# A change to a kernel

A Trainium2 kernel in raw Bass for eight cores. Each change is traced through the code before it is run; then its result is given, and at the end why.

## The inputs

From the reference program:

~~~python
kernel_name = 'mk_decoder_preln_d1_seqx_r4_e43b97'
~~~

The reference program's inputs, by name, type and shape, before any split over the cores:

~~~text
x: float32 [16, 112, 512]
ctx_2048: float32 [16, 375, 512]
mask_BxS2_ik0: int32 [16, 375]
L0_attn_Wq: float32 [512, 512]
L0_attn_Wk: float32 [512, 512]
L0_attn_Wv: float32 [512, 512]
L0_attn_Wo: float32 [512, 512]
L0_attn_Wdown: float32 [32, 32]
L0_attn_Wup: float32 [32, 32]
L0_xattn_Wq: float32 [512, 512]
L0_xattn_bq: float32 [512]
L0_xattn_Wk: float32 [512, 512]
L0_xattn_bk: float32 [512]
L0_xattn_Wv: float32 [512, 512]
L0_xattn_bv: float32 [512]
L0_xattn_Wo: float32 [512, 512]
L0_xattn_bo: float32 [512]
L0_xattn_ln_gamma: float32 [512]
L0_xattn_ln_beta: float32 [512]
L0_xattn_residual_scale: float32 []
L0_ffn_W1: float32 [2048, 512]
L0_ffn_W2: float32 [512, 2048]
L0_ffn_W3: float32 [2048, 512]
~~~

## The kernel

This version passes the check below. Parts that the changes do not touch are left out, as marked.

~~~python
# ... lines 1 to 3 stand in the diff
F32 = mybir.dt.float32
F32R = mybir.dt.float32r
I32 = mybir.dt.int32
ALU = mybir.AluOpType
ACT = mybir.ActivationFunctionType
AX_X = mybir.AxisListType.X
CORES = 8
B, T, D = 16, 112, 512
NB = B // CORES
S = 375
H, DH = 16, 32
F = 2048
P = 128
KC = D // P
HQ = P // DH
PT = NB * T
QT = HQ * T
KT = 3
KP = S // KT
SE = S + 1
EPS = 1e-5
SCALE = float(DH) ** -0.5
CLIP = 50.0
HC = 256
# ... lines 28 to 32 left out
UNITS = NB * KC
TS = 4
HSLOTS = 6
# ... lines 36 to 40 left out
HIDDEN_ORDER = [f for step, n in FFN_STEPS for f in ((2 * n, 2 * n + 1) if step == "turn" else (n,) if step == "up" else ())]
FFN_SPLITS = {("had", 1): "g0", ("had", 3): "g1", ("had", 7): "f6", ("had", 8): "f7", ("had", 12): "g2", ("had", 14): "g3"}
# ... lines 43 to 49 stand in the diff
STAGED = [n for n in SPLITS if n not in ("wv", "ctx0")]
def on_pool(name, half):
# ... lines 52 to 54 left out
def lo_count(name, half):
    done = [(n, h) for n in SPLITS for h in range(2) if on_pool(n, h) == on_pool(name, half)]
    return done.index((name, half)) + 1
def f32(ap):
    return ap.bitcast(F32)
def three_pass(pe, out, w, m, start, stop):
    pe.matmul(out, w[0], m[0], start=start, stop=False)
    pe.matmul(out, w[0], m[1], start=False, stop=False)
    return pe.matmul(out, w[1], m[0], start=False, stop=stop)
def both(pair, *index):
    return [part[index] for part in pair]
SEMS = ("zeroed kbd_zeroed consts_done w2_step rows_ready rsilu_done rhf_done turned ident_in diag_in had_in small_in wide_in bo_in "
# ... lines 67 to 83 stand in the diff
        x_in = [sem(f"x_in_{j}") for j in range(NB)]
        arrived = {(n, h): sem(f"in_{n}_{h}") for n in SPLITS for h in range(2)}
        slots = [[sb(f"slot{n}_{part}", [P, KC * D], F32R) for part in ("hi", "lo")] for n in range(6)]
        raw = [sb(f"raw{n}", [P, KC * D]) for n in range(2)]
        x = sb("x", [T, NB, D])
        xn_rows = sb("xn", [P, NB * D])
# ... lines 90 to 96 stand in the diff
        fold_q, fold_v = sb("fold_q", [P, P]), sb("fold_v", [P, P])
        gamma_beta = sb("gamma_beta", [P, 2 * D])
        gamma, beta = gamma_beta[0:T, 0:D], gamma_beta[0:T, D:2 * D]
        w2_diff = [gamma_beta[:], xn_rows[:]]
        bv = sb("bv", [KP, D])
        ones = sb("ones", [KP, T])
        eps, minus_half = sb("eps", [P, NB]), sb("minus_half", [P, NB])
        bq, bk = sb("bq", [P, KC]), sb("bk", [P, KC])
        mask, maskf, bound = sb("mask", [KP, NB * KT], I32), sb("maskf", [KP, NB * KT]), sb("bound", [KP, NB * KT])
# ... lines 106 to 108 left out
        yst, ymv, ysc = sb("yst", [T, NB, 6]), sb("ymv", [T, NB, 2]), sb("ysc", [T, NB, 4])
        mx, bias = sb("mx", [T, KC, HQ]), sb("bias", [T, KC, HQ])
        total, rtotal = sb("total", [T, 2, HQ]), sb("rtotal", [T, 2, HQ])
        fence = sb("fence", [1, 1])
        bank = [scope.enter_context(nc.psum_tensor(f"bank{n}", [P, 512], F32)) for n in range(8)]
        down_bd, up_bd, had_raw = work[:, 0:P], work[:, P:2 * P], work[:, 2 * P:3 * P]
        ctx0_raw, wv_raw = work[:, 2816:2816 + KC * S], work[:, 4608:4608 + KC * D]
        v = work[0:T, 0:NB * D].rearrange("t (j d) -> t j d", j=NB)
        qraw = work[:, 1024:1024 + KC * PT].rearrange("p (c n) -> p c n", c=KC)
# ... lines 118 to 142 stand in the diff
        def source(name):
            return {"wv": wv_raw, "ctx0": ctx0_raw}.get(name) if name in ("wv", "ctx0") else raw[STAGED.index(name) % 2][:]
        def halves(name, half):
            if name[:3] == "ctx":
                r = slice(2 * half, 2 * half + 2)
                src = source(name)[:, 0:KC * S].rearrange("p (c s) -> p c s", c=KC)[:, r]
                return [src] + [part[:, r, 0:S] for part in context(int(name[3]))]
            r = slice(half * KC * D // 2, (half + 1) * KC * D // 2)
            src = w2_diff[int(name[1]) % 2] if name[0] == "g" and half else source(name)[:, r]
            return [src] + [part[:, r] for part in slots[SLOT[name]]]
        def slot_free(eng, name):
# ... lines 154 to 160 stand in the diff
        GROUP_STEPS = 2 * (2 * 2 + 1)
        def hidden_source(f):
            return bank[6 + f % 2][:, 0:PT] if f < 2 * TS else fly[1][:, f]
        block = scope.enter_context(nc.Block())
        @block.sync
        def _(sp):
            def load(name):
                before = STAGED[STAGED.index(name) - 2] if name in STAGED[2:] else None
                for half in range(2):
                    if before and before[0] == "g" and half == 1:
                        sp.wait_ge(s["w2_step"], 2 * int(before[1]) + 2)
                    elif before:
                        for h in range(2) if before[:3] == "ctx" or name[:3] == "ctx" else (half,):
                            sp.wait_ge(s["pool_lo" if on_pool(before, h) else "split_lo"], lo_count(before, h))
# ... lines 175 to 180 stand in the diff
                    sp.dma_start(dst, dram[name][:, half * n:(half + 1) * n]).then_inc(arrived[name, half], 16)
            for j in range(NB):
                sp.dma_start(x[:, j], dram["x"][:, j]).then_inc(x_in[j], 16)
            sp.dma_start(ident[:], dram["ident"]).then_inc(s["ident_in"], 16)
            load("wk")
            load("wq")
            sp.wait_ge(s["zeroed"], 2)
            for g in range(HQ):
                r = slice(DH * g, DH * g + DH)
                sp.dma_start(down_bd[r, r], dram["wdown_t"]).then_inc(s["diag_in"], 16)
                sp.dma_start(up_bd[r, r], dram["wup"]).then_inc(s["diag_in"], 16)
# ... lines 192 to 211 left out
        def _(pool):
            inverted = [0]
            def inverse_deviation(r, rows_):
# ... lines 215 to 217 left out
                pool.tensor_tensor(veps[:, c], mv[:, c, 1], eps[0:T, c], ALU.add).then_inc(s["veps_done"], 1)
                pool.wait_ge(s["veps_done"], inverted[0])
                pool.tensor_tensor(rstd[:, c], veps[:, c], minus_half[0:T, c], ALU.pow).then_inc(s["rstd_done"], 1)
            def normalise(u):
# ... lines 222 to 235 stand in the diff
                                                   (ysc[:, j, 1:2], minus_half[0:T, 0:1], ALU.pow), (ysc[:, j, 2:3], rs[0:T], ALU.mult))):
                    if step:
                        pool.wait_ge(s["ysc_step"], 4 * j + step)
                    pool.tensor_tensor(ysc[:, j, step:step + 1], a, b, op).then_inc(s["ysc_step"], 1)
            def add_beta(j):
                pool.tensor_tensor(x[:, j], x[:, j], beta, ALU.add).then_inc(s["xb_done"], 1)
            def split_lo(name, parts=(0, 1)):
                pool.wait_ge(s["split_hi"], hi_count(name, 1))
                n = KC * D // 4
                r = slice(parts[0] * n, (parts[-1] + 1) * n)
                src, hi, lo = (a[:, r] for a in halves(name, 1))
                last = pool.tensor_tensor(lo, src, f32(hi), ALU.subtract)
                if parts[-1]:
                    last.then_inc(s["pool_lo"], 1)
# ... lines 250 to 265 left out
            pool.memset(ones[:], 1.0).then_inc(s["consts_done"], 1)
# ... lines 267 to 269 left out
            for part in bd:
                pool.memset(f32(part[:]), 0.0).then_inc(s["kbd_zeroed"], 1)
# ... lines 272 to 274 left out
            pool.wait_ge(s["wide_in"], 48)
            pool.wait_ge(s["xn_done"], 4)
# ... lines 277 to 287 stand in the diff
            delta_scale(1)
            split_lo("f3", (0,))
            inverse_deviation(2, (1,))
            split_lo("f3", (1,))
# ... lines 292 to 304 left out
        def _(pe):
# ... lines 306 to 308 left out
            def transpose_x(r, j, out):
                pe.wait_ge(s["xn_done"], NB * r + j + 1)
                for c in range(KC):
                    last = pe.transpose(out[:, c * T:(c + 1) * T], xn[:, j, c * P:(c + 1) * P], ident[0:T, 0:T])
                last.then_inc(s["xt_ready"], 1)
            def project(name, mts, out, ready, staged=False):
                w = weight(name)
                for o, mt in enumerate(mts):
                    for c in range(KC):
                        if staged and o == 0 and c % 2 == 0:
                            split_ready(name, c // 2)
                        last = three_pass(pe, out[:, o * PT:(o + 1) * PT], both(w, slice(None), c, slice(mt * P, (mt + 1) * P)),
# ... lines 321 to 328 left out
            def context_keys(n, mt):
                w, ctx, out = weight("xk"), context(n), bank[4 + mt % 2]
                for c in range(KC):
                    last = three_pass(pe, out[:, 0:SE], both(w, slice(None), c, slice(mt * P, (mt + 1) * P)),
                                      both(ctx, slice(None), c), c == 0, c == KC - 1)
                last.then_inc(s["ck_ready"], 1)
            def context_values(n, kt, out, parts=range(KC)):
                w, ctx = weight("xv"), context(n)
                for c in parts:
                    last = three_pass(pe, out[0:KP, :], both(ctx, slice(None), c, slice(kt * KP, (kt + 1) * KP)),
# ... lines 339 to 341 left out
            def scores(u):
                j, mt = u // KC, u % KC
# ... lines 344 to 347 left out
            def transpose_p(u):
                pe.wait_ge(s["norm_done"], u + 1)
                for h in range(HQ):
                    last = pe.transpose(bank[u % 4][0:T, h * T:(h + 1) * T], e[:, u % 2, h], ident[0:T, 0:T])
                last.then_inc(s["pt_ready"], 1)
            def attend(u):
                j, mt = u // KC, u % KC
                pe.wait_ge(s["pt_done"], u + 1)
                for h in range(HQ):
                    head = mt * HQ + h
                    last = pe.matmul(bank[6 + j][DH * h:DH * (h + 1), mt * T:(mt + 1) * T], v[:, j, head * DH:(head + 1) * DH],
                                     pt[:, u % 2, h * T:(h + 1) * T], start=True, stop=True)
                last.then_inc(s["av_ready"], 1)
            def fold_outputs(j):
                pe.wait_ge(s["oraw_done"], j + 1)
                pe.matmul(bank[6 + j][:, 0:QT], fold_v[:], oraw[:, j], start=True, stop=True).then_inc(s["of_ready"], 1)
# ... lines 364 to 405 stand in the diff
                    last.then_inc(s["y2_ready"], 1)
            def up_rows(j, c):
                i = TS * j + c
                if i >= 4:
                    pe.wait_ge(s["rhf_done"], i - 3)
                for which in range(2):
                    split_ready(f"f{c}", which)
                    w = chunk(c, which)
                    for kc in range(KC):
                        last = three_pass(pe, bank[i % 4][0:T, which * HC:(which + 1) * HC], both(xt, slice(None), kc, slice(j * T, (j + 1) * T)),
                                          both(w, slice(None), kc), kc == 0, kc == KC - 1)
                last.then_inc(s["rows_ready"], 1)
            def turn(c):
                for t in range(2):
# ... lines 420 to 422 left out
                    for j in range(NB):
                        pe.wait_ge(s["rhf_done"], TS * j + c + 1)
                        last = pe.transpose(bank[6 + f % 2][:, j * T:(j + 1) * T], rows_h[:, TS * j + c, t * P:(t + 1) * P], ident[0:T, 0:T])
# ... lines 426 to 448 left out
            def down(f):
# ... lines 450 to 454 left out
                for j in range(NB):
                    last = three_pass(pe, bank[6 + j][0:T, :], both(hid, slice(None), f, slice(j * T, (j + 1) * T)),
# ... lines 457 to 482 left out
            pe.wait_ge(s["kbd_lo_done"], KC)
            pe.wait_ge(s["qraw_done"], 2)
            for u in range(4):
                if u % 2 == 0:
                    pe.wait_ge(s["q_lo_done"], u // 2 + 1)
# ... lines 488 to 509 stand in the diff
                    pe.wait_ge(s["cv_done"], 1)
                    self_output(0, bank[4])
                attend(u)
                if u + 4 < UNITS:
                    scores(u + 4)
            pe.wait_ge(s["cv_done"], 2)
# ... lines 516 to 518 left out
            pe.wait_ge(s["x1_done"], 1)
# ... lines 520 to 526 left out
            pe.wait_ge(s["cv_done"], 4)
# ... lines 528 to 530 left out
            pe.wait_ge(s["pt_done"], UNITS)
            for mt in range(KC):
                if mt < 2:
# ... lines 534 to 565 stand in the diff
                if step == "rows":
                    up_rows(1, n)
                elif step == "turn":
# ... lines 569 to 576 left out
        def _(act):
            def split_hi(name, which=(0, 1)):
                for half in which:
                    if half == 0:
                        slot_free(act, name)
                    src, hi, _ = halves(name, half)
# ... lines 583 to 608 stand in the diff
                if u >= 2:
                    act.wait_ge(s["pt_ready"], u - 1)
                    act.wait_ge(s["rtotal_done"], u - 1)
                for h in range(HQ):
                    last = act.activation(e[:, u % 2, h], bank[u % 4][0:T, h * T:(h + 1) * T], ACT.Exp, bias=bias[:, mt, h:h + 1],
                                          scale=SCALE, accum_out=total[:, u % 2, h:h + 1])
                last.then_inc(s["exp_done"], 1)
            def pt_copy(u):
# ... lines 617 to 619 left out
                act.activation(pt[:, u % 2], bank[u % 4][0:T, 0:QT], ACT.Copy).then_inc(s["pt_done"], 1)
            def outputs_raw(j):
                act.wait_ge(s["av_ready"], KC * j + KC)
                act.activation(oraw[:, j], bank[6 + j][:, 0:QT], ACT.Copy).then_inc(s["oraw_done"], 1)
            def outputs_hi(j):
# ... lines 625 to 638 stand in the diff
                    act.wait_ge(s["rhf_done"], i - 1)
                act.activation(gs[0:T, i % 2], bank[i % 4][0:T, 0:HC], ACT.Silu).then_inc(s["rsilu_done"], 1)
            def gate(f):
                n = f - 2 * TS
                act.wait_ge(s["gate_ready"], n + 1)
                act.wait_ge(s["hf_done"], n - 1) if n >= 2 else act.wait_ge(s["rhf_done"], 2 * TS - 1 + n)
                act.activation(gs[:, f % 2, 0:PT], bank[GATE_BANK[f % 2]][:, 0:PT], ACT.Silu).then_inc(s["silu_done"], 1)
            def h_hi(f):
                act.wait_ge(s["turned"], f + 1) if f < 2 * TS else act.wait_ge(s["hf_done"], f - 2 * TS + 1)
# ... lines 648 to 653 left out
            def hidden_hi(group):
                act.wait_ge(s["fly_step"], GROUP_STEPS * (group + 1))
                for f in range(group * GROUP, (group + 1) * GROUP, 2):
                    act.activation(hid[0][:, f:f + 2], fly[1][:, f:f + 2], ACT.Copy).then_inc(s["hid_hi_done"], 1)
            split_hi("wk", (0,))
            for j in range(NB):
                x_hi(0, j, bank[6 + j])
            split_hi("wk", (1,))
            split_hi("wq")
            split_hi("wv")
# ... lines 664 to 670 stand in the diff
                               ACT.Copy).then_inc(s["qraw_done"], 1)
            split_hi("ctx0")
            split_hi("xk")
            act.wait_ge(s["folds_done"], 2)
            act.wait_ge(s["had_done"], 1)
            for j in range(NB):
                act.wait_ge(s["v_ready"], j + 1)
                act.activation(v[:, j], bank[4 + j][0:T, :], ACT.Copy).then_inc(s["v_done"], 1)
            for half in range(2):
                act.wait_ge(s["qf_ready"], half + 1)
# ... lines 681 to 691 stand in the diff
                if u == 6:
# ... lines 693 to 699 stand in the diff
                    outputs_raw(0)
                if u >= 6:
                    split_hi("xq", (u - 6,))
            outputs_raw(1)
            outputs_hi(1)
            split_hi("xo")
            for j in range(NB):
                x_hi(1, j, bank[6 + j])
# ... lines 708 to 733 stand in the diff
                    rows_gate(TS + n)
                elif step == "turn":
# ... lines 736 to 748 left out
        def _(dve):
            def split_lo(name, which=(0, 1)):
                for half in which:
                    if not on_pool(name, half):
                        src, hi, lo = halves(name, half)
                        dve.wait_ge(s["split_hi"], hi_count(name, half))
                        dve.tensor_tensor(lo, src, f32(hi), ALU.subtract).then_inc(s["split_lo"], 1)
            def statistics(r, rows_):
                for j in rows_:
                    n = NB * r + j
                    dve.bn_stats(st[:, j], x[:, j]).then_inc(s["stats_done"], 1)
# ... lines 760 to 763 left out
            def apply(r, rows_, ready):
                dve.wait_ge(s["rstd_done"], ready)
                for j in rows_:
                    dve.tensor_scalar(xn[:, j], x[:, j], mv[:, j, 0:1], rstd[:, j:j + 1], ALU.subtract, ALU.mult).then_inc(s["xn_done"], 1)
            def x_lo(r, j, src):
# ... lines 769 to 792 stand in the diff
            def maximum(u):
                mt = u % KC
# ... lines 795 to 797 left out
                dve.reduce_max(mx[:, mt], bank[u % 4][0:T, 0:QT].rearrange("t (h k) -> t h k", h=HQ), AX_X).then_inc(s["mx_done"], 1)
                dve.wait_ge(s["mx_done"], u + 1)
                dve.tensor_scalar(bias[:, mt], mx[:, mt], -SCALE, None, ALU.mult).then_inc(s["bias_done"], 1)
            def invert_total(u):
# ... lines 802 to 804 left out
                dve.reciprocal(rtotal[:, u % 2], total[:, u % 2]).then_inc(s["rtotal_done"], 1)
            def outputs_lo(j):
                dve.wait_ge(s["ot_hi_done"], j + 1)
                dve.tensor_tensor(xt[1][:, :, j * T:(j + 1) * T], bank[6 + j][:, 0:QT].rearrange("p (c t) -> p c t", c=KC),
                                  f32(xt[0][:, :, j * T:(j + 1) * T]), ALU.subtract).then_inc(s["ot_lo_done"], 1)
# ... lines 810 to 840 stand in the diff
            def delta_gamma(j):
# ... lines 842 to 848 stand in the diff
                dve.wait_ge(s["yg_done"], j + 1)
                dve.wait_ge(s["xb_done"], j + 1)
                dve.memset(fence[:], 0.0)
                dve.scalar_tensor_tensor(out=x[:, j], in0=xn[:, j], scalar=ysc[:, j, 3:4], in1=x[:, j],
                                         op0=ALU.mult, op1=ALU.add).then_inc(s["x2_done"], 1)
                dve.wait_ge(s["x2_done"], j + 1)
            def rows_hidden(i):
                dve.wait_ge(s["rsilu_done"], i + 1)
                dve.tensor_tensor(rows_h[:, i], gs[0:T, i % 2], bank[i % 4][0:T, HC:2 * HC], ALU.mult).then_inc(s["rhf_done"], 1)
# ... lines 858 to 866 left out
            def butterfly(a, first, count, stride):
                src, dst = (fly[n][:, first:first + count].rearrange("p (g two s) t -> p g two (s t)", two=2, s=stride) for n in (a, 1 - a))
# ... lines 869 to 894 left out
            split_lo("wk", (1,))
            split_lo("wq")
            split_lo("wv")
            dve.wait_ge(s["folds_ready"], 1)
# ... lines 899 to 905 stand in the diff
            dve.tensor_copy(had[:], had_raw).then_inc(s["had_done"], 1)
            for half in range(2):
                dve.wait_ge(s["q_hi_done"], half + 1)
# ... lines 909 to 928 stand in the diff
                    split_lo("xv" if u < 2 else "wo", (u % 2,))
                if u == 6:
# ... lines 931 to 949 left out
            dve.wait_ge(s["x1_done"], 2)
# ... lines 951 to 954 left out
            split_lo("xo", (1,))
            context_values(4, bank[4])
            for j in range(NB):
                x_lo(1, j, bank[6 + j])
# ... lines 959 to 995 stand in the diff
            add_delta(1)
            statistics(2, (1,))
            rows_hidden(0)
            apply(2, (1,), 5)
# ... lines 1000 to 1006 stand in the diff
            for step, n in FFN_STEPS:
                if step == "rows":
                    rows_hidden(TS + n)
                elif step == "turn":
# ... lines 1011 to 1029 left out
def layouts(i):
# ... lines 1031 to 1033 left out
    def column(v):
# ... lines 1035 to 1056 left out
    for core in range(CORES):
# ... lines 1058 to 1069 left out
    dram = {n[3:]: nc.dram_tensor(n, a.shape, mybir.dt.from_np(a.dtype), kind="ExternalInput").ap() for n, a in cores[0].items()}
# ... lines 1071 to 1074 left out
~~~

## The check

Each version is built for the chip and then run in the instruction-level simulator with its race detector on. The run must end, and the outputs must be finite and agree with the reference within bounds. A version can fail by a data race, a semaphore race, a deadlock, NaN or inf, wrong values, a read of memory that it has not written, or a refusal by the build. The simulator fills memory that was never written with NaN and refuses most reads of bytes that still belong to an earlier tile. The race detector takes semaphore waits and drains, with what follows from them, as order. Queue order serves between TensorE's matmuls and transposes, except in the row-tile case below; on another engine it does not order a compute instruction's write after an earlier compute instruction's read, whatever the distance. It also counts as data races, when nothing orders them, two engines on one PSUM bank and 32-partition quadrant, reads included; two matmuls from different row tiles of one tiling mode into one bank and quadrant; and two Pool instructions in which different Q7 cores both read or both write the same 16 partitions, the cores being counted from each operand's start partition. A wait on an engine's compute instruction covers its earlier compute instructions. Most reads of SBUF or PSUM bytes last written under another tensor's name are refused, padding included.

## Change 1, to the kernel above

~~~diff
--- before.py
+++ after.py
@@ -1,3 +1,4 @@
+import math
 from contextlib import ExitStack
 import concourse.bass as bass
 from concourse import mybir
@@ -43,7 +44,7 @@
 FFN_SPLITS_LO = {("had", 1): "g0", ("up", 8): "g1", ("up", 10): "f6", ("up", 11): "f7", ("up", 14): "g2", ("down", 0): "g3"}
 FLY_AFTER = {("up", 9): (3, 4), ("up", 11): (7, 4), ("up", 12): (7, 8), ("up", 15): (11, 4)}
 GROUP_AFTER = {("up", 13): 0}
-CROSS_SPLITS = {3: "f1", 7: "f2"}
+CROSS_SPLITS = {0: ("f1", (0,)), 1: ("f1", (1,)), 2: ("f2", (0,)), 4: ("f2", (1,))}
 SLOT = {"wk": 0, "wq": 1, "wv": 2, "ctx0": 0, "xk": 4, "ctx1": 1, "xv": 5, "wo": 3, "xq": 4, "xo": 0,
         "f0": 3, "f1": 1, "f2": 5, "f3": 4, "f4": 2, "f5": 0, "g0": 3, "g1": 1, "f6": 5, "f7": 4, "g2": 2, "g3": 0}
 SPLITS = list(SLOT)
@@ -67,17 +68,23 @@
         "stats_done aggr_done veps_done rstd_done xn_done xt_ready xt_hi_done xt_lo_done "
         "folds_ready folds_done had_done split_hi split_lo pool_lo "
         "k_ready kbd_hi_done kbd_lo_done q_ready qraw_done qf_ready q_hi_done q_lo_done v_ready v_done "
-        "ck_ready ck_hi ck_lo cv_ready cv_done "
+        "ck_ready ck_done cv_ready cv_done "
         "sc_ready mx_done bias_done exp_done rtotal_done norm_done pt_ready pt_done av_ready oraw_done "
         "of_ready ot_hi_done ot_lo_done y1_ready x1_done "
-        "cq_ready qbd_hi_done qbd_lo_done cs_ready clip_done cexp_done esum_step cav_ready z_ready "
+        "cq_ready q2_done cs_ready clip_done cexp_done cav_ready "
         "rz_done on_done cot_hi cot_lo y2_ready ystats_done yaggr_done ysc_step yg_done xb_done x2_done "
         "mask_step rs_step gate_ready up_ready silu_done hf_done h_hi_done h_lo_done hd_ready hd_done "
         "fly_step hid_hi_done hid_lo_done y3_ready out_ready out_done").split()
 def build(nc, dram):
     with ExitStack() as scope:
+        home = {}
+        cursor = [nc.sbuf_base]
         def sb(name, shape, dt=F32):
-            return scope.enter_context(nc.sbuf_tensor(name, shape, dt))
+            home[name] = -(-cursor[0] // 32) * 32
+            cursor[0] = home[name] + 4 * math.prod(shape[1:])
+            return nc.alloc_sbuf_tensor_at(name, shape, dt, offset=home[name])
+        def over(name, first, shape, dt=F32):
+            return nc.alloc_sbuf_tensor_at(name, shape, dt, offset=home[first])
         def sem(name):
             return scope.enter_context(nc.semaphore(name))
         s = {n: sem(n) for n in SEMS}
@@ -90,7 +97,11 @@
         xn = xn_rows[0:T, :].rearrange("t (j d) -> t j d", j=NB)
         xt = [sb(f"xt_{part}", [P, KC, PT], F32R) for part in ("hi", "lo")]
         bd = [sb(f"bd_{part}", [P, KC, NB, HQ, T], F32R) for part in ("hi", "lo")]
-        k2_0 = [sb(f"k2_{part}", [P, KC * SE], F32R) for part in ("hi", "lo")]
+        hs = [sb(f"hs_{part}", [P, KC * SE], F32R) for part in ("hi", "lo")]
+        keys = over("keys", "hs_hi", [P, NB * KC * SE])
+        cross = over("cross", "bd_hi", [P, KC * PT + 2 * NB * QT])
+        k2 = keys[:].rearrange("p (j c s) -> p j c s", j=NB, c=KC)
+        q2 = cross[:, 0:KC * PT].rearrange("p (c n) -> p c n", c=KC)
         work = sb("work", [P, 7680])
         ident = sb("ident", [P, P])
         had = sb("had", [P, P], F32R)
@@ -118,25 +129,25 @@
         e = work[0:T, 1024:1024 + 2 * QT].rearrange("t (b h q) -> t b h q", b=2, h=HQ)
         pt = work[0:T, 1920:1920 + 2 * QT].rearrange("t (b n) -> t b n", b=2)
         oraw = work[:, 2816:2816 + NB * QT].rearrange("p (j n) -> p j n", j=NB)
-        e2 = work[0:KP, 0:2 * KT * QT].rearrange("p (b k n) -> p b k n", b=2, k=KT)
-        esum = work[0:KP, 2688:2688 + 2 * QT].rearrange("p (b n) -> p b n", b=2)
-        rz = work[:, 3584:3584 + 2 * T].rearrange("p (b t) -> p b t", b=2)
-        on = work[:, 3808:3808 + 2 * T].rearrange("p (b t) -> p b t", b=2)
+        e2 = work[0:KP, 0:2 * HQ * QT].rearrange("p (b h n) -> p b h n", b=2, h=HQ)
+        rz = cross[:, KC * PT:KC * PT + NB * QT].rearrange("p (b h t) -> p b h t", b=2 * NB, h=2)
+        on = cross[:, KC * PT + NB * QT:KC * PT + 2 * NB * QT].rearrange("p (b h t) -> p b h t", b=2 * NB, h=2)
         bo_row, ones_row = work[0:1, 4032:4032 + D], ones[0:1, :]
         v2 = work[0:KP, 4608:4608 + NB * KT * D].rearrange("p (j k d) -> p j k d", j=NB, k=KT)
         fly = [work[:, n * FT * PT:(n + 1) * FT * PT].rearrange("p (f t) -> p f t", f=FT) for n in range(2)]
         gs = work[:, 2 * FT * PT:2 * FT * PT + 2 * HC].rearrange("p (b t) -> p b t", b=2)
         at = FT * PT - NB * TS * HC
         rows_h = work[0:T, at:at + NB * TS * HC].rearrange("t (i n) -> t i n", n=HC)
-        hsplit = [part[:, 0:HSLOTS * PT].rearrange("p (b t) -> p b t", b=HSLOTS) for part in k2_0]
+        hsplit = [part[:, 0:HSLOTS * PT].rearrange("p (b t) -> p b t", b=HSLOTS) for part in hs]
         hid = [part[:].rearrange("p c j h t -> p (c j h t)").rearrange("p (f t) -> p f t", f=FT) for part in bd]
         def weight(name):
             return [part[:].rearrange("p (c d) -> p c d", c=KC) for part in slots[SLOT[name]]]
         def context(n):
             return [part[:, 0:KC * SE].rearrange("p (c s) -> p c s", c=KC) for part in slots[SLOT[f"ctx{n}"]]]
         QUERY_BANK = (4, 5, 6, 7)
+        def out_bank(j, pair):
+            return bank[4 + 2 * j + pair]
         GATE_BANK, UP_BANK = (2, 3), (0, 1)
-        k2 = [[part[:, 0:KC * SE].rearrange("p (c s) -> p c s", c=KC) for part in pair] for pair in (k2_0, slots[SLOT["wv"]])]
         def chunk(c, which):
             n = KC * HC
             return [part[:, which * n:(which + 1) * n].rearrange("p (c d) -> p c d", c=KC) for part in slots[SLOT[f"f{c}"]]]
@@ -154,7 +165,7 @@
             for sem_name, value in {
                     "ctx0": (("k_ready", 2),), "ctx1": (("q_ready", 2),), "xq": (("ck_ready", 8),), "xo": (("cv_ready", 3),),
                     "f0": (("y1_ready", 2),), "f1": (("cv_ready", 6),), "f2": (("cv_ready", 6),), "f3": (("cq_ready", KC),),
-                    "f4": (("cs_ready", UNITS * KT),), "f5": (("y2_ready", 2),), "g0": (("rows_ready", TS + 1),), "g1": (("rows_ready", TS + 2),),
+                    "f4": (("x1_done", 1),), "f5": (("y2_ready", 2),), "g0": (("rows_ready", TS + 1),), "g1": (("rows_ready", TS + 2),),
                     "f6": (("rows_ready", TS + 3),), "f7": (("rows_ready", TS + 4),), "g2": (("up_ready", 2),), "g3": (("up_ready", 4),),
             }.get(name, ()):
                 eng.wait_ge(s[sem_name], value)
@@ -175,6 +186,13 @@
                     if name[:3] == "ctx":
                         n = KC * S // 2
                         dst = source(name)[:, half * n:(half + 1) * n]
+                    elif name == "xo":
+                        src = dram[name].rearrange("(h r) (m n) -> r h m n", h=HQ, m=KC)
+                        dst = source(name).rearrange("p (h n) -> p h n", h=HQ)
+                        hs_ = slice(2 * half, 2 * half + 2)
+                        for mt in range(KC):
+                            sp.dma_start(dst[DH * mt:DH * (mt + 1), hs_], src[:, hs_, mt]).then_inc(arrived[name, half], 16)
+                        continue
                     else:
                         n = KC * D // 2
                         dst = source(name)[:, half * n:(half + 1) * n]
@@ -222,14 +240,6 @@
                 pool.wait_ge(s["rtotal_done"], u + 1)
                 pool.tensor_tensor(e[:, u % 2], e[:, u % 2], rtotal[:, u % 2].unsqueeze(2).to_broadcast([T, HQ, T]),
                                    ALU.mult).then_inc(s["norm_done"], 1)
-            def sum_tiles(w):
-                pool.wait_ge(s["cexp_done"], KT * w + 2)
-                if w >= 2:
-                    pool.wait_ge(s["z_ready"], w - 1)
-                pool.tensor_tensor(esum[:, w % 2], e2[:, w % 2, 0], e2[:, w % 2, 1], ALU.add).then_inc(s["esum_step"], 1)
-                pool.wait_ge(s["esum_step"], 2 * w + 1)
-                pool.wait_ge(s["cexp_done"], KT * w + KT)
-                pool.tensor_tensor(esum[:, w % 2], esum[:, w % 2], e2[:, w % 2, 2], ALU.add).then_inc(s["esum_step"], 1)
             def delta_scale(j):
                 pool.wait_ge(s["yaggr_done"], j + 1)
                 for step, (a, b, op) in enumerate(((ymv[:, j, 1:2], rs2[0:T], ALU.mult), (ysc[:, j, 0:1], eps[0:T, 0:1], ALU.add),
@@ -277,11 +287,7 @@
             for j in range(NB):
                 add_beta(j)
             split_lo("f0")
-            for w in range(UNITS - 1):
-                sum_tiles(w)
-                for part in range(2):
-                    if w - 1 - part in CROSS_SPLITS:
-                        split_lo(CROSS_SPLITS[w - 1 - part], (part,))
+            split_lo("f1")
             delta_scale(0)
             inverse_deviation(2, (0,))
             split_lo("f2")
@@ -364,42 +370,36 @@
             def self_output(j, out):
                 pe.wait_ge(s["ot_lo_done"], j + 1)
                 rows("wo", j, xt, out[0:T, :]).then_inc(s["y1_ready"], 1)
-            def cross_scores(w):
-                j, u = w // KC, w % KC
-                for kt in range(KT):
-                    r = KT * w + kt
-                    if r >= 4:
-                        pe.wait_ge(s["clip_done"], r - 3)
-                    three_pass(pe, bank[r % 4][0:KP, 0:QT], both(k2[j], slice(None), u, slice(kt * KP, (kt + 1) * KP)),
-                               [part[:, u, j].rearrange("p h t -> p (h t)") for part in bd], True, True).then_inc(s["cs_ready"], 1)
-            def cross_attend(w):
-                j, u = w // KC, w % KC
-                if w >= 2:
-                    pe.wait_ge(s["on_done"], w - 1)
-                for kt in range(KT):
-                    pe.wait_ge(s["cexp_done"], KT * w + kt + 1)
+            def cross_scores(s_):
+                j, kt = s_ // KT, s_ % KT
+                for mt in range(KC):
                     for h in range(HQ):
-                        head = u * HQ + h
-                        last = pe.matmul(bank[4 + w % 2][DH * h:DH * (h + 1), 0:T], v2[:, j, kt, head * DH:(head + 1) * DH],
-                                         e2[:, w % 2, kt, h * T:(h + 1) * T], start=kt == 0, stop=kt == KT - 1)
+                        if mt == 0 and s_:
+                            pe.wait_ge(s["clip_done"], HQ * (s_ - 1) + h + 1)
+                        r = slice(DH * h, DH * (h + 1))
+                        last = pe.matmul(bank[h][0:KP, mt * T:(mt + 1) * T], k2[r, j, mt, kt * KP:(kt + 1) * KP],
+                                         q2[r, mt, j * T:(j + 1) * T], start=True, stop=True)
+                        if mt == KC - 1:
+                            last.then_inc(s["cs_ready"], 1)
+            def cross_attend(s_):
+                j, kt = s_ // KT, s_ % KT
+                for h in range(HQ):
+                    out = out_bank(j, h // 2)
+                    pe.wait_ge(s["cexp_done"], HQ * s_ + h + 1)
+                    for sums in range(2):
+                        at = (2 * sums + h % 2) * T
+                        for mt in range(KC):
+                            head = mt * HQ + h
+                            w = ones[:, 0:DH] if sums else v2[:, j, kt, head * DH:(head + 1) * DH]
+                            last = pe.matmul(out[DH * mt:DH * (mt + 1), at:at + T], w, e2[:, s_ % 2, h, mt * T:(mt + 1) * T],
+                                             start=kt == 0 and at == 0, stop=kt == KT - 1, skip_group_check=True)
                 last.then_inc(s["cav_ready"], 1)
-            def cross_sums(w):
-                if w < UNITS - 1:
-                    pe.wait_ge(s["esum_step"], 2 * w + 2)
-                    tiles = [esum[:, w % 2]]
-                else:
-                    tiles = [e2[:, w % 2, kt] for kt in range(KT)]
-                for i, tile in enumerate(tiles):
-                    for h in range(HQ):
-                        last = pe.matmul(bank[4 + w % 2][DH * h:DH * (h + 1), T:2 * T], ones[:, 0:DH], tile[:, h * T:(h + 1) * T],
-                                         start=i == 0, stop=i == len(tiles) - 1)
-                last.then_inc(s["z_ready"], 1)
             def cross_output(j, parts=range(KC)):
-                w, out = weight("xo"), bank[6 + j][0:T, :]
+                w, out = weight("xo"), out_bank(j, 0)[0:T, :]
                 if 0 in parts:
                     pe.matmul(out, ones_row, bo_row, start=True, stop=False)
                 for c in parts:
-                    pe.wait_ge(s["cot_lo"], KC * j + c + 1)
+                    pe.wait_ge(s["cot_lo"], 2 * j + c // 2 + 1)
                     last = three_pass(pe, out, both(xt, slice(None), c, slice(j * T, (j + 1) * T)), both(w, slice(None), c),
                                       False, c == KC - 1)
                 if KC - 1 in parts:
@@ -488,22 +488,22 @@
                 scores(u)
             pe.wait_ge(s["v_done"], 2)
             context_keys(0, 1)
-            pe.wait_ge(s["ck_lo"], 1)
+            pe.wait_ge(s["ck_done"], 1)
             context_keys(0, 2)
             for u in range(UNITS):
                 transpose_p(u)
                 if u < 5:
                     if u == 1:
                         split_ready("ctx1")
-                    pe.wait_ge(s["ck_lo"], u + 2)
+                    pe.wait_ge(s["ck_done"], u + 2)
                     context_keys((u + 3) // KC, (u + 3) % KC)
                 elif u == 5:
                     fold_outputs(0)
                     split_ready("xv")
-                    pe.wait_ge(s["ck_lo"], 7)
+                    pe.wait_ge(s["ck_done"], 7)
                     context_values(0, 0, bank[4])
                 elif u == 6:
-                    pe.wait_ge(s["ck_lo"], 8)
+                    pe.wait_ge(s["ck_done"], 8)
                     context_values(0, 1, bank[5])
                 else:
                     split_ready("wo")
@@ -534,32 +534,24 @@
                     pe.wait_ge(s["cv_done"], mt + 5)
                 project("xq", (mt,), bank[QUERY_BANK[mt]], "cq_ready")
             pe.wait_ge(s["consts_done"], 3)
-            for w in range(UNITS):
-                if w < KC:
-                    pe.wait_ge(s["qbd_lo_done"], w + 1)
-                if w == UNITS - 1:
-                    cross_sums(w - 2)
-                cross_scores(w)
-                if 2 <= w < UNITS - 1:
-                    cross_sums(w - 2)
-                if w == 6:
+            pe.wait_ge(s["q2_done"], KC)
+            for s_ in range(NB * KT):
+                cross_scores(s_)
+                if s_:
+                    cross_attend(s_ - 1)
+                if s_ == KT + 1:
                     split_ready("xo")
                     pe.wait_ge(s["bo_in"], 16)
                     cross_output(0)
-                if w:
-                    cross_attend(w - 1)
-            cross_sums(UNITS - 2)
-            cross_attend(UNITS - 1)
-            cross_sums(UNITS - 1)
-            cross_output(1, range(KC // 2))
-            transpose_x(2, 0, bank[6])
-            cross_output(1, range(KC // 2, KC))
-            pe.wait_ge(s["clip_done"], KT * UNITS)
+            cross_attend(NB * KT - 1)
+            transpose_x(2, 0, out_bank(0, 1))
+            cross_output(1)
+            pe.wait_ge(s["clip_done"], HQ * NB * KT)
             pe.wait_ge(s["xt_lo_done"], 5)
             for c in range(TS):
                 up_rows(0, c)
                 if c == TS - 2:
-                    transpose_x(2, 1, bank[7])
+                    transpose_x(2, 1, out_bank(1, 1))
             pe.wait_ge(s["xt_lo_done"], 6)
             pe.wait_ge(s["had_done"], 1)
             for step, n in FFN_STEPS:
@@ -583,26 +575,26 @@
                     if name[0] == "g":
                         act.wait_ge(s["w2_step"], 2 * int(name[1]) + 2)
                     else:
-                        act.wait_ge(arrived[name, half], 16)
+                        act.wait_ge(arrived[name, half], 16 * KC if name == "xo" else 16)
                     act.activation(hi, src, ACT.Copy).then_inc(s["split_hi"], 1)
             def x_hi(r, j, src):
                 act.wait_ge(s["xt_ready"], NB * r + j + 1)
                 act.activation(xt[0][:, :, j * T:(j + 1) * T], src[:, 0:QT].rearrange("p (c t) -> p c t", c=KC),
                                ACT.Copy).then_inc(s["xt_hi_done"], 1)
-            def diagonal_hi(mts, src, column, done):
+            def diagonal_hi(mts, src, done):
                 for o, mt in enumerate(mts):
                     for g in range(HQ):
                         r = slice(DH * g, DH * (g + 1))
                         dst, part = bd[0][r, mt, :, g], src[r, o * PT:(o + 1) * PT].rearrange("p (j t) -> p j t", j=NB)
-                        if column is None:
-                            last = act.activation(dst, part, ACT.Copy)
-                        else:
-                            last = act.activation(dst, part, ACT.Identity, bias=column[r, mt:mt + 1])
+                        last = act.activation(dst, part, ACT.Copy)
                     last.then_inc(s[done], 1)
-            def context_keys_hi(i):
+            def context_keys(i):
                 n, mt = i // KC, i % KC
                 act.wait_ge(s["ck_ready"], i + 1)
-                act.activation(k2[n][0][:, mt], bank[4 + mt % 2][:, 0:SE], ACT.Identity, bias=bk[:, mt:mt + 1]).then_inc(s["ck_hi"], 1)
+                act.activation(k2[:, n, mt], bank[4 + mt % 2][:, 0:SE], ACT.Identity, bias=bk[:, mt:mt + 1]).then_inc(s["ck_done"], 1)
+            def cross_query(mt):
+                act.wait_ge(s["cq_ready"], mt + 1)
+                act.activation(q2[:, mt], bank[QUERY_BANK[mt]][:, 0:PT], ACT.Identity, bias=bq[:, mt:mt + 1]).then_inc(s["q2_done"], 1)
             def exp(u):
                 mt = u % KC
                 act.wait_ge(s["bias_done"], u + 1)
@@ -625,14 +617,14 @@
                 act.wait_ge(s["of_ready"], j + 1)
                 act.activation(xt[0][:, :, j * T:(j + 1) * T], bank[6 + j][:, 0:QT].rearrange("p (c t) -> p c t", c=KC),
                                ACT.Copy).then_inc(s["ot_hi_done"], 1)
-            def cross_exp(w):
-                for kt in range(KT):
-                    act.wait_ge(s["clip_done"], KT * w + kt + 1)
-                    act.activation(e2[:, w % 2, kt], e2[:, w % 2, kt], ACT.Exp, scale=SCALE).then_inc(s["cexp_done"], 1)
-            def cross_out_hi(w):
-                j, u = w // KC, w % KC
-                act.wait_ge(s["on_done"], w + 1)
-                act.activation(xt[0][:, u, j * T:(j + 1) * T], on[:, w % 2], ACT.Copy).then_inc(s["cot_hi"], 1)
+            def cross_exp(s_):
+                for h in range(HQ):
+                    act.wait_ge(s["clip_done"], HQ * s_ + h + 1)
+                    act.activation(e2[:, s_ % 2, h], e2[:, s_ % 2, h], ACT.Exp, scale=SCALE).then_inc(s["cexp_done"], 1)
+            def cross_out_hi(j):
+                for p in range(2):
+                    act.wait_ge(s["on_done"], 2 * j + p + 1)
+                    act.activation(xt[0][:, 2 * p:2 * p + 2, j * T:(j + 1) * T], on[:, 2 * j + p], ACT.Copy).then_inc(s["cot_hi"], 1)
             def rows_gate(i):
                 act.wait_ge(s["rows_ready"], i + 1)
                 if i >= 2:
@@ -664,7 +656,7 @@
             act.wait_ge(s["kbd_zeroed"], 2)
             for half in range(2):
                 act.wait_ge(s["k_ready"], half + 1)
-                diagonal_hi((2 * half, 2 * half + 1), bank[half], None, "kbd_hi_done")
+                diagonal_hi((2 * half, 2 * half + 1), bank[half], "kbd_hi_done")
             for half in range(2):
                 act.wait_ge(s["q_ready"], half + 1)
                 act.activation(qraw[:, 2 * half:2 * half + 2].rearrange("p c n -> p (c n)"), bank[2 + half][:, 0:2 * PT],
@@ -681,11 +673,11 @@
                 act.activation(xt[0][:, 2 * half:2 * half + 2].rearrange("p c n -> p (c n)"), bank[6 + half][:, 0:2 * PT],
                                ACT.Copy).then_inc(s["q_hi_done"], 1)
             act.wait_ge(s["small_in"], 64)
-            context_keys_hi(0)
+            context_keys(0)
             exp(0)
             split_hi("ctx1", (0,))
             exp(1)
-            context_keys_hi(1)
+            context_keys(1)
             split_hi("ctx1", (1,))
             for u in range(UNITS):
                 pt_copy(u)
@@ -693,7 +685,7 @@
                     outputs_hi(0)
                 if u + 2 < UNITS:
                     exp(u + 2)
-                    context_keys_hi(u + 2)
+                    context_keys(u + 2)
                 if u < 4:
                     split_hi("xv" if u < 2 else "wo", (u % 2,))
                 if u == 4:
@@ -708,26 +700,22 @@
             split_hi("f0")
             act.wait_ge(s["sc_ready"], UNITS)
             for mt in range(KC):
-                act.wait_ge(s["cq_ready"], mt + 1)
-                diagonal_hi((mt,), bank[QUERY_BANK[mt]], bq, "qbd_hi_done")
-            for w in range(UNITS):
-                cross_exp(w)
-                if w >= 2:
-                    cross_out_hi(w - 2)
-                for half in range(2):
-                    if w - half in CROSS_SPLITS:
-                        split_hi(CROSS_SPLITS[w - half], (half,))
-            cross_out_hi(UNITS - 2)
-            x_hi(2, 0, bank[6])
-            cross_out_hi(UNITS - 1)
-            split_hi(CROSS_SPLITS[UNITS - 1], (1,))
+                cross_query(mt)
+            for s_ in range(NB * KT):
+                cross_exp(s_)
+                if s_ == KT:
+                    cross_out_hi(0)
+                if s_ in CROSS_SPLITS:
+                    split_hi(*CROSS_SPLITS[s_])
+            x_hi(2, 0, out_bank(0, 1))
+            cross_out_hi(1)
             split_hi("f3")
             for c in range(TS):
                 rows_gate(c)
                 if c == 0:
                     split_hi("f4")
                 if c == TS - 2:
-                    x_hi(2, 1, bank[7])
+                    x_hi(2, 1, out_bank(1, 1))
             split_hi("f5")
             for step, n in FFN_STEPS:
                 if step == "rows":
@@ -769,24 +757,15 @@
                 dve.wait_ge(s["xt_hi_done"], NB * r + j + 1)
                 dve.tensor_tensor(xt[1][:, :, j * T:(j + 1) * T], src[:, 0:QT].rearrange("p (c t) -> p c t", c=KC),
                                   f32(xt[0][:, :, j * T:(j + 1) * T]), ALU.subtract).then_inc(s["xt_lo_done"], 1)
-            def diagonal_lo(mts, src, column, hi_done, done):
+            def diagonal_lo(mts, src, hi_done, done):
                 dve.wait_ge(s[hi_done], mts[-1] + 1)
                 for o, mt in enumerate(mts):
                     for g in range(HQ):
                         r = slice(DH * g, DH * (g + 1))
                         hi, lo = bd[0][r, mt, :, g], bd[1][r, mt, :, g]
                         part = src[r, o * PT:(o + 1) * PT].rearrange("p (j t) -> p j t", j=NB)
-                        if column is None:
-                            last = dve.tensor_tensor(lo, part, f32(hi), ALU.subtract)
-                        else:
-                            last = dve.scalar_tensor_tensor(out=lo, in0=part, scalar=column[r, mt:mt + 1], in1=f32(hi),
-                                                            op0=ALU.add, op1=ALU.subtract)
+                        last = dve.tensor_tensor(lo, part, f32(hi), ALU.subtract)
                     last.then_inc(s[done], 1)
-            def context_keys_lo(i):
-                n, mt = i // KC, i % KC
-                dve.wait_ge(s["ck_hi"], i + 1)
-                dve.scalar_tensor_tensor(out=k2[n][1][:, mt], in0=bank[4 + mt % 2][:, 0:SE], scalar=bk[:, mt:mt + 1],
-                                         in1=f32(k2[n][0][:, mt]), op0=ALU.add, op1=ALU.subtract).then_inc(s["ck_lo"], 1)
             def context_values(i, src):
                 dve.wait_ge(s["cv_ready"], i + 1)
                 dve.tensor_tensor(v2[:, i // KT, i % KT], src[0:KP, :], bv[:], ALU.add).then_inc(s["cv_done"], 1)
@@ -810,31 +789,29 @@
             def add_self(j, src):
                 dve.wait_ge(s["y1_ready"], j + 1)
                 dve.tensor_tensor(x[:, j], src[0:T, :], x[:, j], ALU.add).then_inc(s["x1_done"], 1)
-            def clip(w):
-                if w >= 2:
-                    dve.wait_ge(s["cav_ready"], w - 1)
-                    dve.wait_ge(s["esum_step"], 2 * w - 2)
-                for kt in range(KT):
-                    r = KT * w + kt
-                    n = (w // KC) * KT + kt
-                    dve.wait_ge(s["cs_ready"], r + 1)
-                    dve.tensor_scalar(e2[:, w % 2, kt], bank[r % 4][0:KP, 0:QT], bound[:, n:n + 1], -CLIP / SCALE,
+            def clip(s_):
+                if s_ >= 2:
+                    dve.wait_ge(s["cav_ready"], s_ - 1)
+                for h in range(HQ):
+                    dve.wait_ge(s["cs_ready"], HQ * s_ + h + 1)
+                    dve.tensor_scalar(e2[:, s_ % 2, h], bank[h][0:KP, 0:QT], bound[:, s_:s_ + 1], -CLIP / SCALE,
                                       ALU.min, ALU.max).then_inc(s["clip_done"], 1)
-            def cross_out(w):
-                dve.wait_ge(s["z_ready"], w + 1)
-                dve.reciprocal(rz[:, w % 2], bank[4 + w % 2][:, T:2 * T]).then_inc(s["rz_done"], 1)
-                dve.wait_ge(s["rz_done"], w + 1)
-                if w >= 2:
-                    dve.wait_ge(s["cot_lo"], w - 1)
-                dve.tensor_tensor(on[:, w % 2], bank[4 + w % 2][:, 0:T], rz[:, w % 2], ALU.mult).then_inc(s["on_done"], 1)
-            def cross_out_lo(w):
-                j, u = w // KC, w % KC
-                dve.wait_ge(s["cot_hi"], w + 1)
-                dve.tensor_tensor(xt[1][:, u, j * T:(j + 1) * T], on[:, w % 2], f32(xt[0][:, u, j * T:(j + 1) * T]),
-                                  ALU.subtract).then_inc(s["cot_lo"], 1)
+            def cross_out(j):
+                dve.wait_ge(s["cav_ready"], KT * (j + 1))
+                for p in range(2):
+                    parts = out_bank(j, p)[:, 0:QT].rearrange("p (s h t) -> p s h t", s=2, h=2)
+                    dve.reciprocal(rz[:, 2 * j + p], parts[:, 1]).then_inc(s["rz_done"], 1)
+                    dve.wait_ge(s["rz_done"], 2 * j + p + 1)
+                    dve.tensor_tensor(on[:, 2 * j + p], parts[:, 0], rz[:, 2 * j + p], ALU.mult).then_inc(s["on_done"], 1)
+            def cross_out_lo(j):
+                for p in range(2):
+                    dve.wait_ge(s["cot_hi"], 2 * j + p + 1)
+                    part = slice(2 * p, 2 * p + 2), slice(j * T, (j + 1) * T)
+                    dve.tensor_tensor(xt[1][:, part[0], part[1]], on[:, 2 * j + p], f32(xt[0][:, part[0], part[1]]),
+                                      ALU.subtract).then_inc(s["cot_lo"], 1)
             def delta_statistics(j):
                 dve.wait_ge(s["y2_ready"], j + 1)
-                dve.bn_stats(yst[:, j], bank[6 + j][0:T, :]).then_inc(s["ystats_done"], 1)
+                dve.bn_stats(yst[:, j], out_bank(j, 0)[0:T, :]).then_inc(s["ystats_done"], 1)
                 dve.wait_ge(s["ystats_done"], j + 1)
                 dve.memset(fence[:], 0.0)
                 dve.bn_aggr(ymv[:, j], yst[:, j]).then_inc(s["yaggr_done"], 1)
@@ -842,7 +819,7 @@
                 dve.wait_ge(s["yaggr_done"], j + 1)
                 dve.wait_ge(s["xt_ready"], 4)
                 dve.memset(fence[:], 0.0)
-                dve.scalar_tensor_tensor(out=xn[:, j], in0=bank[6 + j][0:T, :], scalar=ymv[:, j, 0:1], in1=gamma,
+                dve.scalar_tensor_tensor(out=xn[:, j], in0=out_bank(j, 0)[0:T, :], scalar=ymv[:, j, 0:1], in1=gamma,
                                          op0=ALU.subtract, op1=ALU.mult).then_inc(s["yg_done"], 1)
             def add_delta(j):
                 dve.wait_ge(s["ysc_step"], 4 * j + 4)
@@ -899,7 +876,7 @@
             dve.tensor_copy(fold_q[:], bank[5][:, 0:P]).then_inc(s["folds_done"], 1)
             dve.tensor_copy(fold_v[:], bank[5][:, P:2 * P]).then_inc(s["folds_done"], 1)
             for half in range(2):
-                diagonal_lo((2 * half, 2 * half + 1), bank[half], None, "kbd_hi_done", "kbd_lo_done")
+                diagonal_lo((2 * half, 2 * half + 1), bank[half], "kbd_hi_done", "kbd_lo_done")
             split_lo("ctx0")
             split_lo("xk")
             dve.wait_ge(s["had_in"], 16)
@@ -909,20 +886,16 @@
                 dve.tensor_tensor(xt[1][:, 2 * half:2 * half + 2].rearrange("p c n -> p (c n)"), bank[6 + half][:, 0:2 * PT],
                                   f32(xt[0][:, 2 * half:2 * half + 2].rearrange("p c n -> p (c n)")), ALU.subtract).then_inc(s["q_lo_done"], 1)
             dve.wait_ge(s["small_in"], 64)
-            context_keys_lo(0)
             maximum(0)
             maximum(1)
             split_lo("ctx1", (0,))
             invert_total(0)
             maximum(2)
-            context_keys_lo(1)
             maximum(3)
             split_lo("ctx1", (1,))
             for u in range(UNITS):
                 if u + 1 < UNITS:
                     invert_total(u + 1)
-                if u + 2 < UNITS:
-                    context_keys_lo(u + 2)
                 if u + 4 < UNITS:
                     maximum(u + 4)
                 if u < 4:
@@ -959,37 +932,22 @@
             context_values(5, bank[5])
             split_lo("f0")
             dve.wait_ge(s["mask_step"], 3)
-            for mt in range(KC):
-                diagonal_lo((mt,), bank[QUERY_BANK[mt]], bq, "qbd_hi_done", "qbd_lo_done")
-                if mt:
-                    clip(mt - 1)
-            late_lo = {3: (0,), 4: (1,), 5: (2,)}
-            for w in range(2, UNITS):
-                if w == UNITS - 1:
-                    cross_out(w - 2)
-                    delta_statistics(0)
-                if w >= KC - 1:
-                    clip(w)
-                for n in late_lo.get(w, ()):
-                    cross_out_lo(n)
-                if w < UNITS - 1:
-                    cross_out(w - 2)
-                if w - 1 in CROSS_SPLITS:
-                    split_lo(CROSS_SPLITS[w - 1])
-                if w == KC + 1:
-                    cross_out_lo(w - 2)
+            for s_ in range(KT + 1):
+                clip(s_)
+                if s_ in CROSS_SPLITS:
+                    split_lo(*CROSS_SPLITS[s_])
+            cross_out(0)
+            cross_out_lo(0)
+            clip(KT + 1)
+            delta_statistics(0)
+            clip(KT + 2)
             delta_gamma(0)
             add_delta(0)
             statistics(2, (0,))
-            cross_out_lo(UNITS - 4)
-            cross_out_lo(UNITS - 3)
-            cross_out(UNITS - 2)
+            cross_out(1)
             apply(2, (0,), 4)
-            cross_out_lo(UNITS - 2)
-            cross_out(UNITS - 1)
-            x_lo(2, 0, bank[6])
-            cross_out_lo(UNITS - 1)
-            split_lo(CROSS_SPLITS[UNITS - 1])
+            x_lo(2, 0, out_bank(0, 1))
+            cross_out_lo(1)
             split_lo("f3")
             delta_statistics(1)
             delta_gamma(1)
@@ -1000,7 +958,7 @@
             rows_hidden(1)
             split_lo("f4")
             rows_hidden(2)
-            x_lo(2, 1, bank[7])
+            x_lo(2, 1, out_bank(1, 1))
             rows_hidden(TS - 1)
             split_lo("f5")
             late = []
~~~

### Trace

**Step 1. The diff, hunk by hunk.**
- `math` import: serves `sb`.
- `CROSS_SPLITS`: steps 0, 1, 2, 4 for halves of f1 and f2.
- `SEMS`: drops `ck_hi ck_lo qbd_* esum_step z_ready`, adds `ck_done q2_done`.
- `sb`/`over`: explicit offsets, and aliases placed by name.
- `hs`, `keys`, `cross`, `k2`, `q2`: `keys` over `hs_hi`, `cross` over `bd_hi`.
- `e2`, `rz`, `on`: `e2` grows to 2 x 4 x 448 columns of `work`; the other two move into `cross`.
- `out_bank`: banks 4, 5 for j=0 and 6, 7 for j=1.
- `f4` wait: `x1_done` 1.
- `xo` load: four DMAs per half, in permuted rows.
- Pool: `sum_tiles` removed, plain `split_lo("f1")`.
- PE: `cross_scores`, `cross_attend`, `cross_output` rewritten; new loop over six steps.
- ACT: `context_keys`, `cross_query`, `cross_exp`, `cross_out_hi`.
- DVE: `clip`, `cross_out`, `cross_out_lo`, new order of the tail.

**Step 2. Do the aliases fit?** `hs_hi` has 4 x 376 = 1504 words, 6016 bytes, which is 188 x 32, so `hs_lo` follows without a gap. `keys` needs 2 x 4 x 376 = 3008 words, 12032 bytes, exactly the pair. `cross` needs 896 + 1792 = 2688 words; `bd_hi` has 4 x 2 x 4 x 112 = 3584. Both fit.

**Step 3. Are alias bytes read under the name that wrote them?** `k2[:, n, mt]` is written whole (376 columns) by `context_keys` under `keys`, eight times, and PE reads it under the same view. `q2` is written by `cross_query` on all 128 partitions, `rz` and `on` by `cross_out`. Before `cross` is overwritten, ACT runs `act.wait_ge(s["sc_ready"], UNITS)`, after PE's last self-attention read of `bd`; the DVE reads of `bd_hi` precede the scores through `kbd_lo_done`. That closes the write after read.

**Step 4. The `xo` load.** With `(h r) (m n)`, source element [r, h, m, n] is row h*32+r of chunk m, so head m*4+h, dimension r. It lands on partition 32m+r, chunk h. `cross_attend` writes head mt*4+h to partitions 32mt onward, and `on[:, 2j+p]` goes to chunks 2p and 2p+1, so the contraction matches. Four DMAs add 64, and ACT waits for `16 * KC` = 64. Only the full total is used, so the Trainium skill's warning in "DMA: Bandwidth & Descriptors" about partial counts on a shared semaphore does not bite.

**Step 5. Cross scores, row tiles and banks 0 to 3.** Head h contracts 32 partitions from 32h and always writes `bank[h]`, so different row tiles never share a bank. At s_=0 there is no clip wait; PE has passed `pt_done` UNITS, the last ACT reads of those banks. At s_=1, h=0 the wait is `clip_done` 1; at s_=5, h=3 it is 4*4+3+1 = 20, the last clip of step 4 on bank 3. Each clip reads columns 0:448 of its bank. Ordered. The bound column is `s_`, equal to j*3+kt.

**Step 6. `e2` in `work`.** It covers columns 0 to 3583, over old `v`, `e`, `pt` and part of `oraw`. The first clip waits `cs_ready` 1, which covers all earlier PE reads of these. `bo_row` starts at 4032, clear of it. At s_=2, `clip` waits `cav_ready` 1, after attend(0) read slot 0. Closed.

**Step 7. Accumulation in `cross_attend`.** `start=kt == 0 and at == 0` fires for even h with `sums` 0, once per mt, hence once per bank and quadrant at kt=0. The other three column ranges then meet cleared bits and overwrite, and kt=1, 2 add. This is the one-`first_mm` idiom that the "PSUM — Partial Sum Buffer" page of the Trainium skill permits for disjoint columns. First writes to banks 4 to 7 follow `q2_done` KC, so the query reads are over.

**Step 8. Split counts.** ACT issues f1 halves at 0 and 1, f2 halves at 2 and 4, in `SPLITS` order. DVE's loop stops at s_=3, so it never calls f2 half 1; Pool calls `split_lo("f2")`, which handles half 1. The body of `on_pool` is left out, but Pool handled f1 and f2 before as well. For `f4`, slot 2 was last read by the v projection, which precedes `x1_done` on PE. No fault is seen.

**Step 9. Does anything order the output bias matmul after the reads of bank 4?** Once attend(2) ends, bank 4 holds sums for j=0. DVE reads them in `cross_out(0)`: `dve.reciprocal(rz[:, 2 * j + p], parts[:, 1])` and the multiply by `parts[:, 0]`. PE at s_=4 issues `cross_scores(4)`, `cross_attend(3)`, then `cross_output(0)`, whose first instruction is `pe.matmul(out, ones_row, bo_row, start=True, stop=False)` with `out` = `out_bank(0, 0)[0:T, :]`, bank 4, columns 0 to 511. The `cot_lo` wait stands after it, inside the `for c` loop.

The earlier waits are these:
- `cross_scores(4)` waits `clip_done` 13 to 16, the clips of step 3.
- `cross_attend(3)` waits `cexp_done` 13 to 16, the exponentials of step 3.
- Then come `split_ready("xo")`, whose splits DVE made before the cross loop, and `bo_in`.

DVE's order is `for s_ in range(KT + 1)` with clips 0 to 3, then `cross_out(0)`. ACT's order is `cross_exp(3)`, then `cross_out_hi(0)`. All those waits are met by work issued before `cross_out(0)`, so none covers its reads.

**Step 10. How bad is it?** PE may overwrite partitions 0 to 111 of bank 4, all four quadrants, while DVE reads numerators and sums there. The "PSUM — Partial Sum Buffer" page says the hardware does not arbitrate between a TensorE write and a VectorE read of one bank and quadrant. Formerly this output lay in `bank[6 + j]`, apart from the attend banks 4 and 5, so an early bias matmul did no harm.

**Step 11. The same place for j=1.** PE first runs `transpose_x(2, 0, ...)`, which waits `xn_done` 5. DVE gives that in `apply(2, (0,), 4)`, after `cross_out(1)`, so the reads of bank 6 are covered. The transpose into bank 5 also follows `cross_out(0)`. Only j=0 is open.

**Step 12. Could a deadlock come first?** PE waits `cot_lo` 2; DVE reaches it through `cav_ready` 3 and ACT's `cot_hi`, with no need of later PE work. `delta_statistics(0)` waits `y2_ready` 1, which PE gives at s_=4. The tail runs attend(5), `cross_out(1)`, apply, transpose, `x_hi`, `cross_out_hi(1)`, `cross_out_lo(1)` without a cycle.

**Step 13. Weighing.** The certain fault is the unordered pair of step 9: the bias matmul into bank 4 against the reads of `cross_out(0)`, absent of any semaphore path on every schedule. Wrong values could follow from it, but the race detector should report the pair first. The forecast is a data race.

Verdict before the run: it fails with a data race (chance of passing: 5 in 100).

### Result

The version failed with a data race.

~~~text
PsumBankConflict: PSUM bank conflict (core 0): PE WRITE(bank4) and the earlier DVE READ(bank4) both use PSUM bank 4, partitions 0-31, and nothing orders them: the earlier instruction is DVE instruction #120 and engine PE is only synchronized with DVE instructions through #118.
Prior Instruction I-2607 : DVE TensorTensor wait:S[rz_done]>=1 out=[dt.float32@cross_72_set+1792:[[2688, 128], [1, 224]]] in=[dt.float32@bank4_set:[[512, 128], [1, 224]], dt.float32@cross_72_set+896:[[2688, 128], [1, 224]]] op=AluOpType.mult  update:S[on_done]++1
Current Instruction I-1133 :  PE Matmult wait:S[bo_in]>=16 out=[dt.float32@bank4_set:[[512, 112], [1, 512]]] in=[dt.float32@work_73_set+4032:[[7680, 1], [1, 512]], dt.float32@ones_80_set:[[112, 1], [1, 112]]] start_tensor_calc=True stop_tensor_calc=False tile_size=(32, 128) tile_position=(0, 0) 
~~~

## Trying a fix

Step 9 found this fault: the PE write to bank 4 is the bias matmul waiting `bo_in`, and DVE #120 is the multiply in `cross_out(0)` that raises `on_done` to 1, beyond #118. A wait for `on_done` at `2 * j + 1` must precede that matmul; step 11 clears j=1.

~~~diff
--- before.py
+++ after.py
@@ -398,4 +398,5 @@
                 w, out = weight("xo"), out_bank(j, 0)[0:T, :]
                 if 0 in parts:
+                    pe.wait_ge(s["on_done"], 2 * j + 1)
                     pe.matmul(out, ones_row, bo_row, start=True, stop=False)
                 for c in parts:
~~~

The count 1, or 3 for j=1, comes from the multiply that last reads the output bank, and covers the reciprocal before it. `cross_out(0)` needs only `cav_ready` 3, issued at s_=3, and `cross_out(1)` needs 6, issued before `cross_output(1)`, so no cycle arises. Bank 5 or 7 is not touched by the bias. The remaining risk is a later fault in the reused storage or FFN lines that the first race hid. A pass is likely. Chance of passing: 80 in 100.

The patched version passed the check.

The patched version passed, so no race that the first one hid shows up in this check; it was not run on a chip. The patch cures the fault and gives up only the early bias matmul for j=0. For j=1 the wait adds no order, because `transpose_x(2, 0, ...)` already waits for `xn_done` 5. Waiting for the first `cot_lo` count ahead of the bias would serve too, but later than needed; that placement was not run.

## Why change 1 failed

The rule is that of the PSUM page in the Trainium skill: two engines on one bank and 32-partition quadrant need a semaphore path between them. Before the change no such path was needed here, since attention used banks 4 and 5 and the output `bank[6 + j]`. On a chip the missing wait is harmful too: the page gives a collision error with wrong reads where the two accesses meet in time, and an early bias would overwrite the numerators and sums.

The trace in hindsight. Steps 9 and 10 decided it, and the message bears them out. Step 11's finding that only j=0 is open agrees with the code. The pass of the patched version settles the doubts of steps 2 to 8 and 12 for the simulator. Step 8 rested partly on the left-out body of `on_pool`.

To carry over. When an output is moved into a PSUM bank that another engine has just been reading, check that the first write there, even a bias matmul ahead of the main loop, is ordered after the last such read, by its own wait or by an earlier one that covers that read.
